# A change to a kernel

A Trainium2 kernel in Tile. Each change is traced through the code before it is run; then its result is given, and at the end why.

## The inputs

The reference program's inputs, by name, type and shape:

~~~text
x: float32 [1, 256, 64, 64]
L0_conv_Wq: float32 [256, 256]
L0_conv_Wk: float32 [256, 256]
L0_conv_Wv: float32 [256, 256]
L0_conv_Wout: float32 [256, 768]
L0_conv_bout: float32 [256]
L1_conv_w_in: float32 [256, 256]
L1_conv_b_in: float32 [256]
L1_conv_dw_w: float32 [256, 1, 3, 3]
L1_conv_dw_b: float32 [256]
L1_conv_ln_g: float32 [256]
L1_conv_ln_b: float32 [256]
L1_conv_w_off: float32 [256, 144]
L1_conv_b_off: float32 [144]
L1_conv_w_mask: float32 [256, 72]
L1_conv_b_mask: float32 [72]
L1_conv_w_out: float32 [256, 256]
L1_conv_b_out: float32 [256]
L1_conv_bn_g: float32 [256]
L1_conv_bn_b: float32 [256]
L1_conv_bn_mean: float32 [256]
L1_conv_bn_var: float32 [256]
L2_attn_wq_w: float32 [256, 256]
L2_attn_wq_b: float32 [256]
L2_attn_wk_w: float32 [256, 256]
L2_attn_wk_b: float32 [256]
L2_attn_wv_w: float32 [256, 256]
L2_attn_wv_b: float32 [256]
L2_attn_wo_w: float32 [256, 256]
L2_attn_wo_b: float32 [256]
L2_attn_wg_w: float32 [1, 1024]
L2_attn_wg_b: float32 [1]
L2_attn_kv_norm_scale: float32 [1, 8, 1, 32, 32]
L2_attn_qk_norm_scale: float32 [1, 8, 1]
L2_ffn_router_w: float32 [8, 256]
L2_ffn_w1: float32 [8, 256, 256]
L2_ffn_b1: float32 [8, 256]
L2_ffn_w2: float32 [8, 256, 256]
L2_ffn_b2: float32 [8, 256]
L3_attn_Wq: float32 [256, 256]
L3_attn_bq: float32 [256]
L3_attn_Wk: float32 [256, 256]
L3_attn_bk: float32 [256]
L3_attn_Wv: float32 [256, 256]
L3_attn_bv: float32 [256]
L3_ffn_Wg: float32 [256, 8]
L3_ffn_bg: float32 [8]
L3_ffn_W1: float32 [8, 256, 1024]
L3_ffn_b1: float32 [8, 1024]
L3_ffn_W2: float32 [8, 1024, 256]
L3_ffn_b2: float32 [8, 256]
~~~

## The kernel

This version passes the check below. Parts that the changes do not touch are left out, as marked.

~~~python
from contextlib import ExitStack
import numpy as np
import concourse.bass as bass
import concourse.tile as tile
from concourse import mybir
from concourse.ap import dram_disjoint_views
from concourse.masks import make_identity
F32 = mybir.dt.float32
BF16 = mybir.dt.bfloat16
I32 = mybir.dt.int32
AF = mybir.ActivationFunctionType
ALU = mybir.AluOpType
AX = mybir.AxisListType
PSUM = bass.MemoryType.PSUM
DRAM = bass.MemoryType.DRAM
P = 128
C = 256
HW = 64
N = HW * HW
NT = N // P
NB = 512
NBLK = N // NB
TPB = NB // P
NH = 8
D = C // NH
NE = 8
# ... lines 27 to 29 left out
HH = HW // 2
# ... lines 31 to 33 left out
TR, TCOL = 8, 16
HC = TCOL // 2
NU = HW // HC
# ... lines 37 to 39 left out
MT = 2 * P
NTILE = 2 * N // MT + NE - 1
MOST = NTILE - 3
NI = MT // P
CX = C + 4
LAG = 2
PP = {}
# ... lines 47 to 53 stand in the diff
NPP = _at
PR = {}
_at = 0
for _name, _n in [
    ("b_omp", 3 * GP), ("b_in", C),
    ("b_qkv2", 3 * C), ("qk_scale", NH), ("wg_b", 1), ("wo_b", C),
    ("bv3", C), ("bg3", NE),
    ("ln_g", C), ("ln_b", C), ("b_om", 3 * GP),
]:
    PR[_name] = slice(_at, _at + _n)
    _at += _n
NPR = _at
def bc(ap, axis, n):
    ap = ap.unsqueeze(axis)
    shape = list(ap.shape)
    shape[axis] = n
    return ap.to_broadcast(shape)
class Net:
    def __init__(self, tc, A):
        self.tc, self.nc, self.A = tc, tc.nc, A
        self.w = {}
        self.r = {}
    def constants(self, pool):
        nc = self.nc
        self.ident = pool.tile([P, P], F32, tag="ident", name="ident")
        make_identity(nc, self.ident)
        self.ones_row = pool.tile([1, P], F32, tag="ones_row", name="ones_row")
        nc.gpsimd.memset(self.ones_row, 1.0)
# ... lines 82 to 87 stand in the diff
        nc.gpsimd.memset(self.grp, 0.125)
        nc.gpsimd.affine_select(out=self.grp, in_=self.grp, pattern=[[-8, 16], [0, 8]], base=0,
                                channel_multiplier=1, compare_op=ALU.is_ge, fill=0.0)
        nc.gpsimd.affine_select(out=self.grp, in_=self.grp, pattern=[[8, 16], [0, 8]], base=7,
                                channel_multiplier=-1, compare_op=ALU.is_ge, fill=0.0)
# ... lines 93 to 101 left out
    def rows(self, pool, first, last):
        lo, hi = PR[first].start, PR[last].stop
        pr = pool.tile([P, hi - lo], F32, tag=f"pr_{first}", name="pr", bufs=1)
        self.nc.scalar.dma_start(out=pr, in_=self.A["pr"][lo:hi].partition_broadcast(P))
        for name, at in PR.items():
            if lo <= at.start and at.stop <= hi:
                self.r[name] = pr[:, at.start - lo : at.stop - lo]
    def par(self, name, i=0, n=1):
        at = PP[name].start + i
        return self.pp[:, at : at + n]
    def row(self, name):
        return self.r[name]
    def mm(self, out, pairs):
        for i, (lhsT, rhs) in enumerate(pairs):
            self.nc.tensor.matmul(out, lhsT, rhs, start=(i == 0), stop=(i == len(pairs) - 1))
# ... lines 117 to 123 left out
    def group_norm(self, x, dst):
        nc, tc = self.nc, self.tc
        with tc.tile_pool(name="gn", bufs=1) as pool:
            mv = pool.tile([P, 2, 2], F32, tag="mv", name="gn_mv")
# ... lines 128 to 140 left out
        with tc.tile_pool(name="gn_ps", bufs=1, space=PSUM) as ps:
# ... lines 142 to 153 left out
    def layer_norm(self, pool, x, out, eps, on_act=False):
        stats, root, scales, apply = self.norm_parts(pool, x, out, eps, on_act)
        stats(range(x.shape[1]))
        root()
        r, shift = scales()
        apply()
        return r, shift
    def norm_parts(self, pool, x, out, eps, on_act):
# ... lines 162 to 164 left out
        room = lambda nm, *more: pool.tile([P, TPB] + list(more), F32, tag=nm, name=nm)[:, :n]
        st, mv = room("ln_st", 6), room("ln_mv", 2)
        got = {}
        def stats(tiles):
            for i in tiles:
                nc.vector.bn_stats(st[:, i, :], x[:, i, :])
# ... lines 171 to 178 stand in the diff
            shift = got["shift"] = room("ln_shift") if on_act else None
            if on_act:
                nc.vector.scalar_tensor_tensor(shift, mv[:, :, 0], -1.0, r, ALU.mult, ALU.mult)
            return r, shift
        def apply():
            r, shift = got["r"], got["shift"]
            for i in range(n):
                if on_act:
                    nc.scalar.activation(to(i), x[:, i, :], AF.Identity, bias=shift[:, i : i + 1], scale=r[:, i : i + 1])
                else:
                    nc.vector.tensor_scalar(to(i), x[:, i, :], mv[:, i, 0:1], r[:, i : i + 1], ALU.subtract, ALU.mult)
        return stats, root, scales, apply
    def to_channels(self, ps_pool, tag, src, dst, *more, on_act=False):
        nc = self.nc
        for k in range(2):
            ps = ps_pool.tile([P, NB], F32, tag=tag, name="tr_ps")
            for i in range(TPB):
                for z, a in enumerate((src,) + more):
                    nc.tensor.matmul(ps[:, i * P : (i + 1) * P], a[:, i, k * P : (k + 1) * P], self.ident, is_transpose=True,
                                     start=(i == 0 and z == 0), stop=(i == TPB - 1 and z == len(more)))
            if k == 0 or on_act:
                nc.scalar.copy(dst[:, k, :], ps)
            else:
                nc.vector.tensor_copy(dst[:, k, :], ps)
    def consts0(self, pool):
# ... lines 204 to 209 left out
        self.gate = pool.tile([P, TR, HW + 1], F32, tag="gate", name="gate")
        nc.gpsimd.memset(self.gate, 1.0)
        nc.gpsimd.memset(self.gate[:, :, 0:1], 0.0)
    def masks0(self, pool, tmp):
# ... lines 214 to 245 left out
            at = tmp.tile([P, 10 * TR], F32, tag="at", name="m_at", bufs=2)[:, : n * w].rearrange("p (n w) -> p n w", n=n)
# ... lines 247 to 250 left out
        for ws, nr, n in ((32, 2, 10), (16, 1, 14)):
            rows = tmp.tile([P, 3, TR], F32, tag=f"rows{ws}", name="m_rows")
            cols = tmp.tile([P, 5, TCOL], F32, tag=f"cols{ws}", name="m_cols")
# ... lines 254 to 278 left out
        for ws, n, rows, halves in made:
# ... lines 280 to 284 left out
        for to, of in ((0, 0), (6, 4)):
            nc.gpsimd.tensor_copy(M[16][:, :, to : to + 2], bc(M[32][:, 1, of : of + 2], 1, 3))
        return M
    def layer0(self, xc, x, xd, done):
        nc, tc = self.nc, self.tc
        mom = self.mom
        with tc.tile_pool(name="l0", bufs=1) as pool, tc.tile_pool(name="l0d", bufs=1, space=DRAM) as dpool:
# ... lines 292 to 304 left out
            ):
# ... lines 306 to 309 left out
                with tc.tile_pool(name="l0m", bufs=1) as tmp, tc.manual_schedule(engines={ET.DVE, ET.Pool, ET.Activation}):
                    root = tmp.tile([P, 1], F32, tag="root", name="m_root")
# ... lines 312 to 314 left out
                    T = tpool.tile([P, HW + 1, HW + 1], F32, tag="T", name="l0_T")
# ... lines 316 to 367 left out
    def channels0(self, hf, y, dst, nb, base, ps, also=None):
        nc = self.nc
        blk = slice(nb * NB, (nb + 1) * NB)
        p = ps.tile([P, NB], F32, tag="qk", name="l0_qk_ps", bufs=3)
        cols = slice(base + hf * P, base + hf * P + P)
# ... lines 373 to 380 left out
        rows = T[:, 1:].rearrange("p (i r) x -> p i r x", r=TR)
        add = lambda o, a: nc.vector.tensor_tensor(o, o, a, ALU.add)
# ... lines 383 to 386 left out
        for go in rest:
# ... lines 388 to 400 left out
            kt4 = wp.tile([P, TPB, P], F32, tag="kt", name="l0_kt")
            ss = wp.tile([P, TPB, 4], F32, tag="ss", name="l0_ss")
            sq = wp.tile([P, TPB, 4, D], F32, tag="sq", name="l0_sq", bufs=1)
# ... lines 404 to 418 left out
        def values(nb, kt4, ss, ps_v):
            ts = slice(nb * TPB, (nb + 1) * TPB)
            vb = wp.tile([P, TPB, P], F32, tag="vb", name="l0_vb") if v is None else v[:, ts, :]
            nc.vector.reciprocal(ss, ss)
            for i, p in zip(range(0, TPB, 2), ps_v):
                vs = vb[:, i : i + 2, :].rearrange("p t (h c) -> p t h c", c=D)
                nc.vector.tensor_mul(vs, p, bc(ss[:, i : i + 2], 3, D))
            nc.sync.dma_start(out=vd[ts].rearrange("t p c -> p t c"), in_=vb)
            return kt4, vb
        def tiles(nb, kt4, vb):
            sums = [ps.tile([P, TPB, D], F32, tag="qk", name="l0_S_ps", bufs=3) for _ in range(2)]
            for i in range(TPB):
                for h in range(4):
                    for b, p in enumerate(sums):
                        half, hp = slice(b * HW, (b + 1) * HW), slice(h * D, (h + 1) * D)
                        self.mm(p[hp, i, :], [(kt4[half, i, hp], vb[half, i, hp])])
            for b, p in enumerate(sums):
                nc.scalar.copy(S[:, nb, b::2, :], p)
# ... lines 437 to 475 left out
        for go in behind:
# ... lines 477 to 489 left out
            pairs = pool.tile([P, NBLK, 4, D], F32, tag="pairs", name="l0_pairs")
# ... lines 491 to 502 left out
            def rows():
                ends, two = S[:, 0:8:7], S[:, 1:7:5]
                plus(ends, R[:, 0:5:4], R[:, 1:6:4])
                plus(two, R[:, 2:7:4], R[:, 3:8:4])
                plus(ends, ends, two)
                for i in range(1, 4):
                    plus(S[:, i], S[:, i - 1], R[:, i + 3])
                    plus(S[:, 7 - i], S[:, 8 - i], R[:, 4 - i])
                nc.sync.dma_start(out=fard[hf], in_=S)
# ... lines 512 to 558 left out
        for I in range(NBLK):
# ... lines 560 to 617 left out
    def region0(self, full, jobs, wp, ps, after, before=None):
# ... lines 619 to 622 left out
        heads = [(pair, j, slice((2 * pair + j) * D, (2 * pair + j + 1) * D)) for j in range(2) for pair in range(2)]
# ... lines 624 to 694 left out
        def scale():
            nc.vector.tensor_mul(o[:, 0, :], o[:, 0, :], rcp[0])
            if hf == 0:
                self.clear_list(I, o[:, 0, :], wp)
        cols = slice(I * NB, (I + 1) * NB)
# ... lines 700 to 708 left out
        def project(m):
            def go():
                p = ps.tile([P, NB], F32, tag="cx", name="l0_x_ps")
                self.mm(p, [(w["w_out0"][:, wi * 2 + hf, m * P : (m + 1) * P], o[:, wi, :]) for wi in range(3)])
                pv = p.rearrange("p (u r c) -> p u r c", u=NU, r=TR)
                xv = xs[:, m, :].rearrange("p (r u c) -> p u r c", r=TR, u=NU)
                nc.vector.tensor_add(xv, xv, pv)
                if hf == 1:
                    nc.vector.bn_stats(st[m][:, I, :], xs[:, m, :])
                if m == 1:
                    nc.sync.dma_start(out=xd.rearrange("m p n -> p m n")[:, :, cols], in_=xs)
            return go
# ... lines 721 to 732 left out
        with tc.tile_pool(name="l1", bufs=1) as pool:
# ... lines 734 to 767 left out
        for at in (0, VW - 2):
# ... lines 769 to 771 left out
        def values(b):
            vs = wp.tile([P, TPB, C], F32, tag="vs", name="l1_v", bufs=2)
            for i in range(0, TPB, 2):
                p = ps.tile([P, 2, C], F32, tag="acc", name="l1_v_ps", bufs=2)
                for j in range(2):
                    r = b * TPB + i + j
                    for kt in range(2):
                        for h in range(2):
                            nc.tensor.matmul(p[h * HW : (h + 1) * HW, j, :], y[:, kt, h, r + 1, 1 : HW + 1],
                                             w["w_in1"][:, kt, :], start=(kt == 0), stop=(kt == 1))
                nc.vector.tensor_add(vs[:, i : i + 2, :], p, bc(self.row("b_in"), 1, 2))
            for h in range(2):
                r0 = HH * h + b * TPB + 2
                nc.sync.dma_start(out=vt[2 : HW + 2, r0 : r0 + TPB, :], in_=vs[h * HW : (h + 1) * HW])
# ... lines 786 to 796 left out
        with self.tc.manual_schedule(engines={mybir.EngineType.PE}):
# ... lines 798 to 840 left out
        mv = wp.tile([P, R, 2], F32, tag="mv", name="l1_mv")
# ... lines 842 to 855 left out
        def norm():
            for r in range(R):
                nc.vector.bn_stats(st[:, r, :], f[r // 2][:, r % 2, :])
                nc.vector.bn_aggr(mv[:, r, :], st[:, r, :])
            rs = self.rstd(wp, mv[:, :, 1], 1e-5, "l1_rstd")
            for i in range(2):
                n.append(wp.tile([P, 2, C], F32, tag="n", name="l1_n"))
                for j in range(2):
                    r = 2 * i + j
                    nc.vector.tensor_scalar(n[i][:, j, :], f[i][:, j, :], mv[:, r, 0:1], rs[:, r : r + 1], ALU.subtract, ALU.mult)
        def turn(i):
            fT.append(wp.tile([P, 2, 2, P], F32, tag="fT", name="fT"))
            p = ps.tile([P, 2, 2, P], F32, tag="c", name="l1_c_ps")
            for j in range(2):
                for kt in range(2):
                    nc.tensor.transpose(p[:, kt, j, :], n[i][:, j, kt * P : (kt + 1) * P], self.ident)
            for kt in range(2):
                nc.scalar.activation(fT[i][:, kt], p[:, kt], AF.Gelu, bias=self.par("ln_b", kt), scale=self.par("ln_g", kt))
        def project(i):
            p = ps.tile([P, 2, 3 * GP], F32, tag="m", name="om_ps")
            for j in range(2):
                self.mm(p[:, j, :], [(fT[i][:, kt, j, :], w["w_om1p"][:, kt, :]) for kt in range(2)])
            nc.vector.tensor_add(om[:, 2 * i : 2 * i + 2, :], p, bc(self.row("b_omp"), 1, 2))
        call = lambda g, *a: lambda: g(*a)
# ... lines 880 to 908 left out
        def across():
            nc.gpsimd.tensor_tensor(ax, hx, bc(om[:, :, 2 * GP :], 2, 3), ALU.mult)
        def columns(kx):
            ks = slice(kx * K3, (kx + 1) * K3)
            tmp = wp.tile([P, R, 2, 3, K3], F32, tag="tmp", name="l1_tmp", bufs=1) if kx else None
# ... lines 914 to 920 left out
        def rows(dy):
            ts = [term(dy - ky, ky) for ky in range(3) if 0 <= dy - ky < 3]
            if len(ts) == 1:
                nc.gpsimd.tensor_copy(wg[:, :, dy], ts[0])
            else:
                nc.gpsimd.tensor_tensor(wg[:, :, dy], ts[0], ts[1], ALU.add)
            if len(ts) == 3:
                nc.gpsimd.tensor_tensor(wg[:, :, dy], wg[:, :, dy], ts[2], ALU.add)
        call = lambda g, *a: lambda: g(*a)
# ... lines 930 to 935 left out
        held = {}
# ... lines 937 to 959 left out
                pr = wp.tile([P, 5, NH, D], F32, tag="pr", name="l1_pr", bufs=3)
# ... lines 961 to 972 left out
        def project(i, aT, m):
            o = ps.tile([P, 2, 2, HW], F32, tag="o", name="l1_o_ps")
            self.mm(o.rearrange("p j h x -> p (j h x)"), [(w["w_out1"][:, kt, m * P : (m + 1) * P], aT[:, kt, :]) for kt in range(2)])
            sl = wp.tile([P, 2, 2, HW], F32, tag="sl", name="sl")
            nc.scalar.activation(sl, o, AF.Silu, bias=bn_t[:, m : m + 1], scale=bn_s[:, m : m + 1])
            xs = sx[:, m, :, 2 * i : 2 * i + 2].rearrange("p h r x -> p r h x")
            nc.vector.tensor_add(xs, xs, sl)
# ... lines 980 to 986 left out
        call = lambda g, *a: lambda: g(*a)
# ... lines 988 to 1013 left out
                        ps = ps_t.tile([P, 2, C], F32, tag="ps", name="pt_ps")
# ... lines 1015 to 1029 left out
        with tc.tile_pool(name="l1a_tok", bufs=4, space=PSUM) as ps:
# ... lines 1031 to 1091 left out
                at = wp.tile([P, T4, GP], F32, tag="at", name="at")
# ... lines 1093 to 1156 left out
    def attn2(self, t, S):
        nc, tc = self.nc, self.tc
        with tc.tile_pool(name="a2", bufs=1) as pool:
            A = {}
            A["qk"] = pool.tile([P, NT, 2 * C], F32, tag="qk", name="a2_qk")
            A["v"] = pool.tile([P, NT, C], F32, tag="v", name="a2_v")
            A["vT"] = pool.tile([P, 2, N], F32, tag="vT", name="a2_vT")
            for nm in ("sim", "gate", "fac"):
                A[nm] = pool.tile([P, 2, NT // 2, NH], F32, tag=nm, name=f"a2_{nm}")
            tri = self.triangle(pool)
            wg_bd = pool.tile([P, 2, P], F32, tag="wg_bd", name="wg_bd")
            self.kv_blocks(pool, None, wg_bd)
            ked = pool.tile([P, 2, D], F32, tag="ked", name="a2_ked")
            nc.sync.dma_start(out=ked, in_=self.A["kvn_ed"].rearrange("(m p d) -> p m d", p=P, d=D))
# ... lines 1171 to 1194 stand in the diff
            with (
                left,
                tc.tile_pool(name="a2x", bufs=2) as wp,
                tc.tile_pool(name="a2x_ps", bufs=1, space=PSUM) as ps,
            ):
                bank = lambda few=False: ps.tile([P, TPB * NE if few else NB], F32, tag="few" if few else "r", name="f_r_ps")
                def route(t0, T):
                    n = A["qk"][:, t0 : t0 + T, :].rearrange("p t c -> p (t c)")[:, : T * CX]
                    nT = A["v"][:, t0 : t0 + T, :].rearrange("p t c -> p (t c)").rearrange("p (a n) -> p a n", a=2)
                    return self.route_parts(t0, T, t, S, wp, n.rearrange("p (i c) -> p i c", c=CX), nT, bank)
# ... lines 1205 to 1211 left out
    def kv_blocks(self, pool, kv_bd, wg_bd):
        nc, A = self.nc, self.A
# ... lines 1214 to 1221 left out
        for h in range(4):
            hp = slice(h * D, (h + 1) * D)
            if kv_bd is not None:
                nc.vector.tensor_copy(kv_bd[hp, :, hp], kvd[hp])
            nc.vector.tensor_mul(wg_bd[hp, :, hp], kvd[hp], bc(wg[hp], 1, 2))
    def triangle(self, pool):
        nc = self.nc
        tri = pool.tile([P, P], F32, tag="tri", name="tri", bufs=1)
        nc.gpsimd.memset(tri, 1.0)
# ... lines 1231 to 1298 stand in the diff
        def product(ti):
            if ti % 8 == 0:
                banks.append(ps.tile([P, 8, 2, D], F32, tag=f"st{ti // 8}", name="a2_st_ps"))
            for m in range(2):
                for h in range(4):
                    hp, at = slice(h * D, (h + 1) * D), slice(m * P + h * D, m * P + (h + 1) * D)
                    nc.tensor.matmul(banks[-1][hp, ti % 8, m, :], A["v"][:, ti, at], A["qk"][:, ti, C + at.start : C + at.stop], start=True, stop=True)
            if ti % 4 == 3 or ti == NT - 2:
                lo = ti // 4 * 4
                nc.scalar.copy(st[:, lo + 1 : ti + 2], banks[-1][:, lo % 8 : ti % 8 + 1])
# ... lines 1309 to 1311 left out
    def attn2_fac(self, A):
        nc, tc = self.nc, self.tc
        ET = mybir.EngineType
        NS, L = NT // 2, 2 * P
# ... lines 1316 to 1319 left out
        ):
            states = self.attn2_states(A, ps)
            def beside(n):
                for go in states[:n]:
                    go()
                del states[:n]
# ... lines 1326 to 1328 left out
            nc.vector.tensor_reduce(seg, self.ident.rearrange("p (s h) -> p s h", h=NH), AX.X, ALU.add)
            nc.vector.tensor_reduce(hot, self.ident.rearrange("p (s h) -> p h s", h=NH), AX.X, ALU.add)
            nc.gpsimd.tensor_copy(hotT.rearrange("p (s h) -> p s h", h=NH), bc(self.ident[:NH, :NH], 1, NS))
            rows = ps.tile([P, 2, 2, P], F32, tag="rows", name="a2_rows")
            for j, nm in enumerate(("gate", "sim")):
                for a in range(2):
                    nc.tensor.transpose(rows[:, j, a, :], A[nm][:, a].rearrange("p s h -> p (s h)"), self.ident)
# ... lines 1336 to 1348 stand in the diff
                for j, f in enumerate(first):
# ... lines 1350 to 1357 stand in the diff
                nc.vector.tensor_reduce(out, z, AX.X, ALU.add)
                return out
            ends = pool.tile([P, 4], F32, tag="ends", name="a2_ends")
            nc.vector.tensor_reduce(ends[:, 0:1], g, AX.X, ALU.add)
            nc.vector.tensor_reduce(ends[:, 1:2], s, AX.X, ALU.max)
# ... lines 1363 to 1366 left out
            c2 = carry([ends[:, 0:1], ends[:, 1:2]], sums_and_tops, (0.0, -3e38), 8)
            mx = pool.tile([P, L + 1], F32, tag="mx", name="a2_mx")
            nc.vector.tensor_copy(mx[:, 0:1], c2[:, 1:2])
            nc.vector.tensor_tensor_scan(mx[:, 1:], s, s, c2[:, 1:2], ALU.max, ALU.max)
            far = pool.tile([P, L], F32, tag="far", name="a2_far")
            nc.scalar.activation(far, mx[:, 1:], AF.Exp, scale=-1.0, bias=c2[:, 1:2])
            nc.vector.tensor_sub(s, s, mx[:, 1:])
            nc.scalar.activation(s, s, AF.Exp)
            dec = pool.tile([P, L], F32, tag="dec", name="a2_dec")
            nc.vector.tensor_sub(dec, mx[:, :L], mx[:, 1:])
            nc.scalar.activation(dec, dec, AF.Exp)
# ... lines 1378 to 1395 stand in the diff
                nc.tensor.transpose(p[:, a, :], s[:, a * P : (a + 1) * P], self.ident)
            nc.vector.tensor_copy(A["fac"].rearrange("p a s h -> p a (s h)"), p)
    def attn2_sum(self, t, A, tri, ked, wp, ps, route):
        nc, w = self.nc, self.w
        ET = mybir.EngineType
        U = NT // 2
        qTs, sms, cTs, R = {}, {}, {}, {}
        room = lambda i: w["w_qkv2"].rearrange("p k n -> p (k n)")[:, i * NB : (i + 1) * NB].rearrange("p (m j n) -> p m j n", m=2, j=2)
        two = lambda u: slice(2 * u, 2 * u + 2)
        keys = lambda ti: A["qk"][:, ti, C:]
# ... lines 1406 to 1413 stand in the diff
                for j in range(2):
                    nc.tensor.transpose(p[:, m, j, :], A["qk"][:, 2 * u + j, m * P : (m + 1) * P], self.ident)
            qTs[u] = room(u % 2)
            nc.scalar.copy(qTs[u], p)
# ... lines 1418 to 1425 left out
                            nc.tensor.matmul(s[:, i, m, j, :], A["vT"][hp, m, (2 * u + j) * P : (2 * u + j + 1) * P], qTs[u][hp, m, j, :],
                                             start=True, stop=True)
# ... lines 1428 to 1454 left out
        def out(u):
            o = ps.tile([P, 2, C], F32, tag="o", name="a2_o_ps")
            for j in range(2):
                self.mm(o[:, j, :], [(cTs[u][:, kt, j, :], w["w_o2"][:, kt, :]) for kt in range(2)])
            nc.vector.tensor_add(t[:, two(u), :], t[:, two(u), :], o)
        def do(u, late, name, *args):
            r, odd = divmod(u - late - 2, 2)
            if not odd and 0 <= r < U // 2:
                if r not in R:
                    R[r] = route(r * TPB, TPB)
# ... lines 1465 to 1479 stand in the diff
                do(u, 2, "move", range(0, 2))
                do(u, 4, "find")
                do(u, 4, "weigh")
# ... lines 1483 to 1486 left out
                if 0 < u <= U:
                    out(u - 1)
                do(u, -1, "stats", range(0, 2))
# ... lines 1490 to 1502 left out
    def attn2_any(self, t):
        nc, tc, w = self.nc, self.tc, self.w
        with tc.tile_pool(name="a2", bufs=1) as pool:
            ctxt = pool.tile([P, NT, C], F32, tag="ctxt", name="ctxt")
            sim = pool.tile([P, NT, NH], F32, tag="sim", name="sim")
            gate = pool.tile([P, NT, NH], F32, tag="gate", name="gate")
# ... lines 1509 to 1514 left out
            ):
                for b in range(NBLK):
                    tiles = slice(b * TPB, (b + 1) * TPB)
# ... lines 1518 to 1527 left out
    def attn2_chunks(self, t, ctxt, sim, gate):
        nc, tc, w, A = self.nc, self.tc, self.w, self.A
        with (
            tc.tile_pool(name="a2c", bufs=1) as pool,
            tc.tile_pool(name="a2w", bufs=2) as wp,
            tc.tile_pool(name="a2_ps", bufs=2, space=PSUM) as ps,
            tc.tile_pool(name="a2_psz", bufs=2, space=PSUM) as ps_z,
        ):
# ... lines 1536 to 1538 left out
            wg_bd = pool.tile([P, 2, P], F32, tag="wg_bd", name="wg_bd")
# ... lines 1540 to 1543 left out
            for b in range(NBLK):
                tiles = slice(b * TPB, (b + 1) * TPB)
                n = wp.tile([P, TPB, C], F32, tag="n", name="a2_n", bufs=1)
                self.layer_norm(wp, t[:, tiles, :], n, 1e-5)
                nT = wp.tile([P, 2, NB], F32, tag="nT", name="a2_nT", bufs=1)
# ... lines 1549 to 1554 left out
                        nc.vector.tensor_add(qkv[:, i, lo:hi], p, self.row("b_qkv2")[:, lo:hi])
                q, k = qkv[:, :, 0:C], qkv[:, :, C : 2 * C]
                tmp = wp.tile([P, TPB, 2 * C], F32, tag="tmp", name="a2_tmp", bufs=1)
# ... lines 1558 to 1560 left out
                nc.vector.tensor_mul(sim[:, tiles, :], sim[:, tiles, :], bc(self.row("qk_scale"), 1, TPB))
                kv = qkv[:, :, C:]
                sq = wp.tile([P, TPB, 2 * C], F32, tag="tmp", name="a2_sq", bufs=1)
                nc.scalar.activation(sq, kv, AF.Square)
                ss = wp.tile([P, TPB, 2 * NH], F32, tag="ss", name="a2_ss")
# ... lines 1566 to 1571 left out
                vT = wp.tile([P, 2, NB], F32, tag="vT", name="a2_vT", bufs=1)
# ... lines 1573 to 1582 left out
                nc.vector.tensor_scalar(g, g, self.row("wg_b"), 0.0, ALU.add, ALU.max)
# ... lines 1584 to 1588 left out
                    before = wp.tile([P, 2, P], F32, tag="before", name="a2_before")
# ... lines 1590 to 1631 left out
            gs = pool.tile([NH, N], F32, tag="gs", name="a2s_gs")
# ... lines 1633 to 1658 left out
        self.before = pool.tile([P, P], F32, tag="before", name="before")
# ... lines 1660 to 1678 left out
        part = self.xs[k * N : (k + 1) * N, :].rearrange("(p a) c -> p a c", p=P)
# ... lines 1680 to 1709 left out
        part = self.route_parts(t0, T, t, S, wp, n, nT, bank)
# ... lines 1711 to 1719 left out
        L = S["L"]
        wr = self.w["w_r2" if L == 2 else "w_g3"]
        tiles = slice(t0, t0 + T)
        small = lambda p: p[:, : T * NE].rearrange("p (i e) -> p i e", e=NE)
        flat = lambda a: a.rearrange("p i e -> p (i e)")
        room = lambda nm, *lead: wp.tile([P] + list(lead) + [TPB, NE], F32, tag=nm, name=nm, bufs=1)
        stats, root, to_scales, apply = self.norm_parts(wp, t[:, tiles, :], n[:, :, :C], 1e-5, L == 2)
# ... lines 1727 to 1732 left out
        def norm():
            apply()
            nc.gpsimd.tensor_copy(n[:, :, C], self.out_row[:, tiles])
        def turn(k, on_act=False):
            p = bank()
            for i in range(T):
                nc.tensor.transpose(p[:, i * P : (i + 1) * P], n[:, i, k * P : (k + 1) * P], self.ident)
            (nc.scalar.copy if on_act or k == 0 else nc.vector.tensor_copy)(nT[:, k, :], p[:, : T * P])
# ... lines 1741 to 1799 left out
        ends = tl([NE], "ends")
        nc.vector.tensor_tensor_scan(ends, self.one.to_broadcast([P, NE]), cnt, 0.0, ALU.mult, ALU.add)
        last = tl([1], "last")
# ... lines 1803 to 1818 left out
        rows = tl([NE], "rows")
# ... lines 1820 to 1837 left out
                tc.tile_pool(name=f"f{S['L']}e", bufs=5 if S["L"] == 2 else 3) as wp,
                tc.tile_pool(name=f"f{S['L']}e_ps", bufs=1, space=PSUM) as ps,
# ... lines 1840 to 1847 left out
        nc, A = self.nc, self.A
        L, tab = S["L"], S["tab"]
# ... lines 1850 to 1869 left out
        def turn(x):
            p = ps.tile([P, 2, MT], F32, tag="x", name="f_x_ps", bufs=2)
            for k in range(2):
                for i in range(NI):
                    nc.tensor.transpose(p[:, k, i * P : (i + 1) * P], x[:, i, k * P : (k + 1) * P], self.ident)
            xT = wp.tile([P, 2, MT], F32, tag="xT", name="f_xT")
            nc.vector.tensor_copy(xT, p)
            return xT
# ... lines 1878 to 1950 left out
        tiles = list(tiles)
        nc.scalar.activation(wp.tile([P, 1], F32, tag="g", name="f_gelu", bufs=1), self.one, AF.Gelu)
# ... lines 1953 to 1977 left out
        part = t[:, b * TPB : (b + 1) * TPB, :]
        for r in range(2):
            nc.vector.tensor_tensor(part, part, y[:, r], ALU.add)
    def moe_state(self, pool, L=2):
# ... lines 1982 to 1988 left out
        with tc.tile_pool(name=f"f{L}", bufs=1) as pool:
# ... lines 1990 to 1997 left out
                    nT = wp.tile([P, 2, NB], F32, tag="nT", name="f_nT")
# ... lines 1999 to 2043 left out
                room = lambda: wp.tile([P, TPB * CX + 2 * NB], F32, tag="room", name="f_room")
# ... lines 2045 to 2061 left out
                def norm(b):
                    mv, r = norms.pop(b)
                    nc.vector.reciprocal(r, r)
                    shift = wp.tile([P, TPB], F32, tag="n_shift", name="a3_shift")
                    nc.vector.scalar_tensor_tensor(shift, mv[:, :, 0], -1.0, r, ALU.mult, ALU.mult)
                    for i in range(TPB):
                        nc.scalar.activation(places(b, i), t[:, b * TPB + i, :], AF.Identity, bias=shift[:, i : i + 1], scale=r[:, i : i + 1])
                places = lambda b, i: vs[:, 2 * b + i // 2, 2 * (i % 2) : 2 * (i % 2) + 2, :].rearrange("p s c -> p (s c)")
                def turn(b, k):
                    if k == 0:
                        kss[b] = wp.tile([P, 2, 8, P], F32, tag="ks", name="a3_ks", bufs=1)
                    p = bank()
                    for i in range(TPB):
                        nc.tensor.matmul(p[:, i * P : (i + 1) * P], places(b, i)[:, k * P : (k + 1) * P], self.ident, is_transpose=True,
                                         start=(i == 0), stop=(i == TPB - 1))
                    nc.scalar.copy(kss[b][:, :, 2 * k : 2 * k + 2, :], p.rearrange("p (r s n) -> p r s n", r=2, s=2))
# ... lines 2078 to 2117 left out
                    kt = wp.tile([P, 8, P], F32, tag="kt", name="a3_kt", bufs=4)
# ... lines 2119 to 2272 left out
        with tc.tile_pool(name="a3", bufs=1) as pool:
            nT = pool.tile([P, 2, N], F32, tag="nT", name="a3_nT")
# ... lines 2275 to 2334 left out
    def run(self, x, out):
        tc, nc = self.tc, self.nc
        with tc.tile_pool(name="const", bufs=1) as cpool, ExitStack() as left:
# ... lines 2338 to 2353 left out
            with tc.tile_pool(name="tok", bufs=1) as tpool:
# ... lines 2355 to 2359 left out
                with tc.tile_pool(name="moe", bufs=1, side="right") as mpool:
                    S = self.moe_state(mpool)
# ... lines 2362 to 2376 left out
        with self.tc.tile_pool(name="flag_ps", bufs=1, space=PSUM) as ps:
# ... lines 2378 to 2388 left out
    def general(self, flag, xd, out):
        tc, nc = self.tc, self.nc
        up = nc.values_load(flag[0:1, 0:1])
# ... lines 2392 to 2413 left out
def lay_out(i):
    i = {k: np.asarray(v) for k, v in i.items()}
    cat = np.concatenate
    cols = lambda a: a.reshape(-1, P).T
    w_om = cat([i["L1_conv_w_off"], i["L1_conv_w_mask"]], 1)
    b_om = cat([i["L1_conv_b_off"], i["L1_conv_b_mask"]])
    at = np.arange(2 * GP).reshape(NH, PT, 2).transpose(2, 1, 0).reshape(-1)
    by_point = cat([at, 2 * GP + np.arange(GP).reshape(NH, PT).T.reshape(-1)])
    split = lambda w: w.reshape(NE, -1, P, w.shape[-1]).transpose(0, 2, 1, 3).reshape(NE * P, -1)
    first = lambda w, b: cat([split(w), b.reshape(NE, -1, P).transpose(0, 2, 1).reshape(NE * P, -1)], 1)
    second = lambda w, b: cat([split(w), np.repeat(b, P, 0)], 1)
    a = {
# ... lines 2426 to 2443 left out
        "f2_w1": first(i["L2_ffn_w1"], i["L2_ffn_b1"]),
        "f2_w2": second(i["L2_ffn_w2"], i["L2_ffn_b2"]),
        "f3_w1": first(i["L3_ffn_W1"], i["L3_ffn_b1"]),
        "f3_w2": second(i["L3_ffn_W2"], i["L3_ffn_b2"]),
    }
    dw = i["L1_conv_dw_w"].reshape(2, P, PT).transpose(1, 0, 2).reshape(P, 2 * PT)
    pp = {
        "bout0": cols(i["L0_conv_bout"]), "dw_w": dw, "dw_b": cols(i["L1_conv_dw_b"]),
# ... lines 2452 to 2458 stand in the diff
        "ln_g": i["L1_conv_ln_g"], "ln_b": i["L1_conv_ln_b"],
        "b_om": b_om, "b_omp": b_om[by_point],
        "b_qkv2": cat([i["L2_attn_wq_b"], i["L2_attn_wk_b"], i["L2_attn_wv_b"]]),
        "qk_scale": i["L2_attn_qk_norm_scale"].reshape(-1), "wg_b": i["L2_attn_wg_b"],
        "bv3": i["L3_attn_bv"], "bg3": i["L3_ffn_bg"], "b_in": i["L1_conv_b_in"], "wo_b": i["L2_attn_wo_b"],
    }
    a["pr"] = cat([pr[k] for k in PR])
    return {k: np.ascontiguousarray(v) for k, v in a.items()}
def kernel(**inputs):
# ... lines 2468 to 2472 left out
    A = {}
    feed = {}
    for name, a in arrays.items():
        A[name] = nc.dram_tensor(f"in_{name}", a.shape, mybir.dt.from_np(a.dtype), kind="ExternalInput").ap()
# ... lines 2477 to 2482 left out
~~~

## The check

Each version is built for the chip and then run in the instruction-level simulator with its race detector on. The run must end, and the outputs must be finite and agree with the reference within bounds. A version can fail by a data race, a semaphore race, a deadlock, NaN or inf, wrong values, a read of memory that it has not written, or a refusal by the build. The simulator fills memory that was never written with NaN and refuses most reads of bytes that still belong to an earlier tile. Tile gives a tile its slot at its first write; tiles of one tag take their slots in the order in which the code first writes them, while other ready work may be reordered; a deadlock over slots is found when the kernel is built. The race detector takes semaphore waits and drains, with what follows from them, as order. Queue order serves between TensorE's matmuls and transposes, except in the row-tile case below; on another engine it does not order a compute instruction's write after an earlier compute instruction's read, whatever the distance. It also counts as data races, when nothing orders them, two engines on one PSUM bank and 32-partition quadrant, reads included; two matmuls from different row tiles of one tiling mode into one bank and quadrant; and two Pool instructions in which different Q7 cores both read or both write the same 16 partitions, the cores being counted from each operand's start partition. A wait on an engine's compute instruction covers its earlier compute instructions. Most reads of SBUF or PSUM bytes last written under another tensor's name are refused, padding included.

## Change 1, to the kernel above

~~~diff
--- before.py
+++ after.py
@@ -47,7 +47,7 @@
 _at = 0
 for _name, _n in [
     ("bout0", 2), ("dw_w", 18), ("dw_b", 2), ("ln_g", 2), ("ln_b", 2), ("b_out", 2), ("bn_g", 2), ("bn_b", 2), ("bn_mean", 2),
-    ("bn_var", 2), ("bq3", 2), ("bk3", 2),
+    ("bn_var", 2), ("bq3", 2), ("bk3", 2), ("bv2", 2),
 ]:
     PP[_name] = slice(_at, _at + _n)
     _at += _n
@@ -82,6 +82,8 @@
         self.one = pool.tile([P, 1], F32, tag="one", name="one")
         nc.gpsimd.memset(self.one, 1.0)
         self.ones_col = self.one
+        self.eps = pool.tile([P, 1], F32, tag="eps", name="eps")
+        nc.gpsimd.memset(self.eps, 1e-5)
         self.flags = pool.tile([P, 3], F32, tag="flags", name="flags")
         self.mom = pool.tile([P, 2, 2], F32, tag="mom", name="mom")
         self.grp = pool.tile([P, 16, 8], F32, tag="grp", name="grp")
@@ -171,8 +173,8 @@
                 nc.vector.bn_aggr(mv[:, i, :], st[:, i, :])
         def root():
             r = got["r"] = room("ln_rstd")
-            nc.vector.tensor_scalar_add(r, mv[:, :, 1], eps)
-            nc.scalar.activation(r, r, AF.Sqrt)
+            assert eps == 1e-5
+            nc.scalar.activation(r, mv[:, :, 1], AF.Sqrt, bias=self.eps[:, 0:1])
         def scales():
             r = got["r"]
             nc.vector.reciprocal(r, r)
@@ -1171,24 +1173,13 @@
             dif = pool.tile([P, 2, D], F32, tag="dif", name="a2_dif")
             nc.vector.tensor_tensor(dif, ked, bc(ked[:, :, 0], 2, D), ALU.not_equal)
             nc.vector.tensor_reduce(self.flags[:, 1:2], dif.rearrange("p m d -> p (m d)"), AX.X, ALU.max)
+            part = pool.tile([P, 4], F32, tag="part", name="a2_part")
+            nc.vector.tensor_reduce(part, self.ident.rearrange("p (h d) -> p h d", d=D), AX.X, ALU.add)
             with (
                 tc.tile_pool(name="a2w", bufs=2) as wp,
                 tc.tile_pool(name="a2_ps", bufs=2, space=PSUM) as ps,
             ):
-                self.rows(wp, "b_qkv2", "b_qkv2")
-                stages = [self.attn2_project(b, t, A, wg_bd, wp, ps) for b in range(NBLK)]
-                go = lambda b, *names: [stages[b][nm]() for nm in names if 0 <= b < NBLK]
-                with tc.manual_schedule(engines={mybir.EngineType.PE}):
-                    go(0, "norm", "turn")
-                    for b in range(-1, NBLK):
-                        go(b + 2, "norm")
-                        go(b + 1, 0)
-                        go(b, "turn_v", "lengths")
-                        go(b + 1, 1, 2)
-                        go(b, "sims")
-                        go(b + 1, 3)
-                        go(b + 2, "turn")
-                        go(b, "gates")
+                self.attn2_project(t, A, wg_bd, part, wp, ps)
             left = ExitStack()
             A["st"] = left.enter_context(tc.tile_pool(name="a2s", bufs=1)).tile([P, NT, 2, D], F32, tag="st", name="a2_st")
             self.attn2_fac(A)
@@ -1231,68 +1222,157 @@
         nc.gpsimd.affine_select(out=tri, in_=tri, pattern=[[1, P]], base=0, channel_multiplier=-1,
                                 compare_op=ALU.is_ge, fill=0.0)
         return tri
-    def attn2_project(self, b, t, A, wg_bd, wp, ps):
+    def attn2_project(self, t, A, wg_bd, part, wp, ps):
         nc, w = self.nc, self.w
-        tiles = slice(b * TPB, (b + 1) * TPB)
-        pairs = slice(2 * b, 2 * b + 2)
+        ET = mybir.EngineType
         heads = lambda x: x.rearrange("p t (h d) -> p t h d", d=D)
-        of = lambda nm: A[nm].rearrange("p a s h -> p s a h")[:, pairs]
         by_tile = lambda x: x.rearrange("p (s a) h -> p s a h", a=2)
-        q, k, v = A["qk"][:, tiles, 0:C], A["qk"][:, tiles, C:], A["v"][:, tiles, :]
-        vT = A["vT"][:, :, b * NB : (b + 1) * NB]
-        room = lambda: wp.tile([P, TPB, C], F32, tag="room", name="a2_room", bufs=3)
+        tiles = lambda b: slice(b * TPB, (b + 1) * TPB)
+        of = lambda nm, b: A[nm].rearrange("p a s h -> p s a h")[:, 2 * b : 2 * b + 2]
+        q, k, v = (lambda b: A["qk"][:, tiles(b), 0:C]), (lambda b: A["qk"][:, tiles(b), C:]), (lambda b: A["v"][:, tiles(b), :])
+        vT = lambda b: A["vT"][:, :, b * NB : (b + 1) * NB]
+        room = lambda nm: wp.tile([P, TPB, C], F32, tag=nm, name="a2_" + nm, bufs=1)
+        few = ps.tile([P, 2, 4, TPB, NH], F32, tag="few", name="a2_few", bufs=1)
+        qk_bias = wp.tile([P, 2 * C], F32, tag="qk_bias", name="a2_qk_bias", bufs=1)
+        nc.scalar.dma_start(out=qk_bias, in_=self.A["pr"][PR["b_qkv2"].start :][: 2 * C].partition_broadcast(P))
         held = {}
-        def norm():
-            held["n"] = wp.tile([P, TPB, C], F32, tag="n", name="a2_n", bufs=1)
-            self.layer_norm(wp, t[:, tiles, :], held["n"], 1e-5, on_act=True)
-        def turn():
-            held["nT"] = wp.tile([P, 2, NB], F32, tag="nT", name="a2_nT", bufs=1)
-            self.to_channels(ps, "a", held["n"], held["nT"], on_act=True)
-        def project(i):
-            ti, nT = b * TPB + i, held["nT"]
-            for dst, lo, hi in ((A["qk"][:, ti, :], 0, 2 * C), (A["v"][:, ti, :], 2 * C, 3 * C)):
-                p = ps.tile([P, hi - lo], F32, tag="b", name="a2_qkv_ps", bufs=4)
-                self.mm(p, [(nT[:, kt, i * P : (i + 1) * P], w["w_qkv2"][:, kt, lo:hi]) for kt in range(2)])
-                nc.vector.tensor_add(dst, p, self.row("b_qkv2")[:, lo:hi])
-        def lengths():
-            ss = wp.tile([P, 2, TPB, NH], F32, tag="ss", name="a2_ss")
-            for j, x in ((1, v), (0, k)):
-                sq = room()
-                nc.scalar.activation(sq, x, AF.Square)
-                nc.vector.tensor_reduce(ss[:, j], heads(sq), AX.X, ALU.add)
-            held["tmp"] = room()
-            nc.gpsimd.tensor_tensor(held["tmp"], q, k, ALU.mult)
-            nc.vector.tensor_scalar_max(ss, ss, 1e-24)
-            nc.scalar.activation(ss, ss, AF.Sqrt)
-            held["r"] = wp.tile([P, TPB, NH], F32, tag="r", name="a2_r")
-            nc.vector.tensor_mul(held["r"], ss[:, 0], ss[:, 1])
-            nc.vector.reciprocal(held["r"], held["r"])
-        def sims():
-            sim = wp.tile([P, TPB, NH], F32, tag="sim", name="a2_simt")
-            nc.vector.tensor_reduce(sim, heads(held["tmp"]), AX.X, ALU.add)
-            nc.vector.tensor_tensor(of("sim"), by_tile(sim), bc(bc(self.row("qk_scale"), 1, 2), 1, 2), ALU.mult)
-        def turn_v():
-            self.to_channels(ps, "a", v, vT, on_act=True)
-        def gates():
-            u = room()
+        def of_block(b):
+            if b not in held:
+                rows = []
+                held[b] = {"rows": rows, "few": few[:, b % 2]}
+                held[b].update(zip(("stats", "root", "scales", "apply"), self.norm_parts(wp, t[:, tiles(b), :], rows, 1e-5, True)))
+            return held[b]
+        def turn(b):
+            h = held[b]
+            h["nT"] = wp.tile([P, 2, NB], F32, tag="nT", name="a2_nT", bufs=2)
+            for m in range(2):
+                p = ps.tile([P, NB], F32, tag="a", name="tr_ps")
+                for i in range(TPB):
+                    nc.tensor.transpose(p[:, i * P : (i + 1) * P], h["rows"][i][:, m * P : (m + 1) * P], self.ident)
+                nc.scalar.copy(h["nT"][:, m, :], p)
+        def values(b):
+            h = held[b]
+            h["sq"] = wp.tile([P, 2, NB], F32, tag="sq", name="a2_sq", bufs=1)
+            for m in range(2):
+                p = ps.tile([P, NB], F32, tag="a", name="a2_v_ps")
+                self.mm(p, [(w["w_qkv2"][:, kt, 2 * C + m * P : 2 * C + (m + 1) * P], h["nT"][:, kt, :]) for kt in range(2)])
+                nc.scalar.activation(vT(b)[:, m, :], p, AF.Identity, bias=self.par("bv2", m))
+                nc.scalar.activation(h["sq"][:, m, :], p, AF.Square, bias=self.par("bv2", m))
+        def value_lengths(b):
+            h = held[b]
+            for i in range(TPB):
+                for m in range(2):
+                    nc.tensor.matmul(h["few"][:, 0, i, 4 * m : 4 * m + 4], h["sq"][:, m, i * P : (i + 1) * P], part, start=True, stop=True)
+        def value_rows(b):
+            for i in range(0, TPB, 2):
+                p = ps.tile([P, 2, C], F32, tag="a", name="a2_vb_ps")
+                for j in range(2):
+                    for m in range(2):
+                        nc.tensor.transpose(p[:, j, m * P : (m + 1) * P], vT(b)[:, m, (i + j) * P : (i + j + 1) * P], self.ident)
+                nc.scalar.copy(v(b)[:, i : i + 2, :], p)
+        def project(b, which):
+            for i in which:
+                p = ps.tile([P, 2 * C], F32, tag="b", name="a2_qkv_ps", bufs=3)
+                self.mm(p, [(held[b]["nT"][:, kt, i * P : (i + 1) * P], w["w_qkv2"][:, kt, : 2 * C]) for kt in range(2)])
+                nc.vector.tensor_add(A["qk"][:, b * TPB + i, :], p, qk_bias)
+        def squares(b):
+            held[b]["ksq"] = room("u")
+            nc.scalar.activation(held[b]["ksq"], k(b), AF.Square)
+        def across(b, half):
+            h = held[b]
+            if half == 0:
+                h["dot"] = room("dot")
+            at = slice(2 * half, 2 * half + 2)
+            nc.gpsimd.tensor_tensor(h["dot"][:, at], q(b)[:, at], k(b)[:, at], ALU.mult)
+        def lengths(b):
+            h = held[b]
+            nc.vector.tensor_reduce(h["few"][:, 1], heads(h["ksq"]), AX.X, ALU.add)
+            nc.vector.tensor_scalar_max(h["few"][:, 0:2], h["few"][:, 0:2], 1e-24)
+            h["kl"] = wp.tile([P, TPB, NH], F32, tag="kl", name="a2_kl", bufs=2)
+            nc.scalar.activation(h["few"][:, 0], h["few"][:, 0], AF.Sqrt)
+            nc.scalar.activation(h["kl"], h["few"][:, 1], AF.Sqrt)
+        def sims(b):
+            h = held[b]
+            nc.vector.tensor_reduce(h["few"][:, 2], heads(h["dot"]), AX.X, ALU.add)
+            nc.vector.tensor_tensor(of("sim", b), by_tile(h["few"][:, 2]), bc(bc(self.row("qk_scale"), 1, 2), 1, 2), ALU.mult)
+        def inverse(b):
+            h = held[b]
+            h["r"] = wp.tile([P, TPB, NH], F32, tag="r", name="a2_r", bufs=2)
+            nc.vector.tensor_mul(h["few"][:, 0], h["few"][:, 0], h["kl"])
+            nc.vector.reciprocal(h["r"], h["few"][:, 0])
+        def mixes(b):
+            h = held[b]
+            h["u"] = room("u")
             for i in range(0, TPB, 2):
                 p = ps.tile([P, 2, 2, P], F32, tag="u", name="a2_u_ps")
                 for j in range(2):
                     for m in range(2):
-                        self.mm(p[:, j, m, :], [(vT[:, m, (i + j) * P : (i + j + 1) * P], wg_bd[:, m, :])])
-                nc.vector.tensor_mul(u[:, i : i + 2, :], p.rearrange("p t m c -> p t (m c)"), k[:, i : i + 2, :])
-            g = wp.tile([P, TPB, NH], F32, tag="g", name="a2_g")
-            nc.vector.tensor_reduce(g, heads(u), AX.X, ALU.add)
-            nc.vector.tensor_mul(g, g, held["r"])
-            nc.vector.tensor_scalar(g, g, self.row("wg_b"), 0.0, ALU.add, ALU.max)
-            nc.vector.tensor_mul(g, g, g)
-            nc.vector.tensor_scalar_add(g, g, 1e-5)
-            nc.scalar.copy(of("gate"), by_tile(g))
-            nc.vector.tensor_mul(g, g, held["r"])
-            nc.gpsimd.tensor_tensor(heads(k), heads(k), bc(g, 3, D), ALU.mult)
-        call = lambda i: lambda: project(i)
-        return {"norm": norm, "turn": turn, "lengths": lengths, "sims": sims, "turn_v": turn_v, "gates": gates,
-                **{i: call(i) for i in range(TPB)}}
+                        self.mm(p[:, j, m, :], [(vT(b)[:, m, (i + j) * P : (i + j + 1) * P], wg_bd[:, m, :])])
+                nc.vector.tensor_mul(h["u"][:, i : i + 2, :], p.rearrange("p t m c -> p t (m c)"), k(b)[:, i : i + 2, :])
+        def mixed(b):
+            nc.vector.tensor_reduce(held[b]["few"][:, 3], heads(held[b]["u"]), AX.X, ALU.add)
+        def gates(b):
+            h = held[b]
+            g, r = h["few"][:, 3], h["r"]
+            nc.vector.tensor_mul(g, g, r)
+            up = wp.tile([P, TPB, NH], F32, tag="up", name="a2_up", bufs=2)
+            nc.vector.tensor_scalar(up, g, self.row("wg_b"), 0.0, ALU.add, ALU.max)
+            nc.vector.scalar_tensor_tensor(g, g, self.row("wg_b"), up, ALU.add, ALU.mult)
+            nc.vector.tensor_scalar_add(of("gate", b), by_tile(g), 1e-5)
+            gr = wp.tile([P, TPB, NH], F32, tag="gr", name="a2_gr", bufs=2)
+            nc.vector.scalar_tensor_tensor(gr, g, 1e-5, r, ALU.add, ALU.mult)
+            nc.gpsimd.tensor_tensor(heads(k(b)), heads(k(b)), bc(gr, 3, D), ALU.mult)
+        def bias(b):
+            nc.gpsimd.tensor_tensor(t[:, tiles(b), :], t[:, tiles(b), :], bc(self.row("wo_b"), 1, TPB), ALU.add)
+        def norm(b):
+            n = room("n")
+            held[b]["rows"] += [n[:, i, :] for i in range(TPB)]
+            held[b]["scales"]()
+            held[b]["apply"]()
+        with self.tc.manual_schedule(engines={ET.PE, ET.DVE, ET.Activation, ET.Pool}):
+            for b in range(2):
+                of_block(b)["stats"](range(TPB))
+                held[b]["root"]()
+            norm(0)
+            turn(0)
+            values(0)
+            norm(1)
+            for b in range(NBLK):
+                last = b == NBLK - 1
+                project(b, (0, 1))
+                across(b, 0)
+                if b > 0:
+                    mixes(b - 1)
+                if b + 1 < NBLK:
+                    turn(b + 1)
+                if b + 2 < NBLK:
+                    of_block(b + 2)["stats"](range(2))
+                project(b, (2, 3))
+                across(b, 1)
+                if b > 0:
+                    mixed(b - 1)
+                squares(b)
+                value_lengths(b)
+                if b > 0:
+                    inverse(b - 1)
+                    gates(b - 1)
+                value_rows(b)
+                if b + 1 < NBLK:
+                    values(b + 1)
+                if b + 2 < NBLK:
+                    held[b + 2]["stats"](range(2, TPB))
+                    held[b + 2]["root"]()
+                lengths(b)
+                if last:
+                    mixes(b)
+                if b + 2 < NBLK:
+                    norm(b + 2)
+                sims(b)
+                bias(b)
+                if last:
+                    mixed(b)
+                    inverse(b)
+                    gates(b)
     def attn2_states(self, A, ps):
         nc = self.nc
         st, banks = A["st"], []
@@ -1336,13 +1416,13 @@
             gs_ = pool.tile([P, 2, L], F32, tag="gs_", name="a2_gs_")
             nc.vector.tensor_copy(gs_, rows.rearrange("p j a n -> p j (a n)"))
             g, s = gs_[:, 0, :], gs_[:, 1, :]
-            def carry(ends, scan, first, fill):
+            def carry(ends, scan, first, fill, wait=lambda: None):
                 R = pool.tile([P, len(ends), NS], F32, tag="R", name="a2_R")
                 for j, e in enumerate(ends):
                     nc.vector.tensor_scalar(R[:, j, :], seg, e, None, ALU.mult)
                 p = ps.tile([NH, len(ends), NS], F32, tag="c8", name="a2_c8")
-                beside(fill)
                 self.mm(p.rearrange("p j s -> p (j s)"), [(hot, R.rearrange("p j s -> p (j s)"))])
+                wait()
                 c = pool.tile([NH, len(ends), NS], F32, tag="c", name="a2_c")
                 nc.vector.tensor_copy(c, p)
                 x = pool.tile([NH, len(first), NS + 1], F32, tag="x", name="a2_x")
@@ -1350,8 +1430,8 @@
                     nc.vector.memset(x[:, j, 0:1], f)
                 scan(x[:, :, 1:], c)
                 p = ps.tile([P, len(first), NS], F32, tag="back", name="a2_back")
-                beside(1)
                 self.mm(p, [(hotT, x[:, :, 0:NS])])
+                beside(fill)
                 z = pool.tile([P, len(first), NS], F32, tag="z", name="a2_z")
                 nc.vector.tensor_tensor(z, p, bc(seg, 1, len(first)), ALU.mult)
                 out = pool.tile([P, len(first)], F32, tag=f"out{len(first)}", name="a2_carry")
@@ -1378,18 +1458,18 @@
             gs = pool.tile([P, L], F32, tag="gs", name="a2_gs")
             nc.vector.tensor_tensor_scan(gs, one.to_broadcast([P, L]), g, c2[:, 0:1], ALU.mult, ALU.add)
             nc.vector.tensor_scalar_add(gs, gs, 1e-5)
+            upto = pool.tile([P, L], F32, tag="upto", name="a2_upto")
             tot = pool.tile([P, L], F32, tag="tot", name="a2_tot")
             nc.vector.tensor_tensor_scan(tot, dec, s, 0.0, ALU.mult, ALU.add)
             c1 = carry([tot[:, L - 1 : L], far[:, L - 1 : L]],
                        lambda x, c: nc.vector.tensor_tensor_scan(x[:, 0, :], c[:, 1, :], c[:, 0, :], 0.0, ALU.mult, ALU.add),
-                       (0.0,), 12)
+                       (0.0,), 12, lambda: nc.vector.reciprocal(upto, gs))
             nc.vector.scalar_tensor_tensor(tot, far, c1[:, 0:1], tot, ALU.mult, ALU.add)
             nc.vector.tensor_scalar_add(tot, tot, 1e-5)
             nc.vector.reciprocal(tot, tot)
             nc.vector.tensor_mul(s, s, tot)
             nc.scalar.activation(s, s, AF.Silu)
-            nc.vector.reciprocal(gs, gs)
-            nc.vector.scalar_tensor_tensor(s, s, 1.0, gs, ALU.add, ALU.mult)
+            nc.vector.scalar_tensor_tensor(s, s, 1.0, upto, ALU.add, ALU.mult)
             beside(len(states))
             p = ps.tile([P, 2, P], F32, tag="fac", name="a2_fac_ps")
             for a in range(2):
@@ -1406,8 +1486,6 @@
         def scale(u):
             qh = A["qk"][:, two(u), 0:C].rearrange("p t (h d) -> p t h d", d=D)
             nc.gpsimd.tensor_tensor(qh, qh, bc(A["fac"][:, :, u, :], 3, D), ALU.mult)
-        def bias(u):
-            nc.gpsimd.tensor_tensor(t[:, two(u), :], t[:, two(u), :], bc(self.row("wo_b"), 1, 2), ALU.add)
         def turn(u):
             p = ps.tile([P, 2, 2, P], F32, tag="r", name="a2_qT_ps")
             for m in range(2):
@@ -1465,15 +1543,12 @@
                 R[r][name](*args)
         with self.tc.manual_schedule(engines={ET.PE, ET.DVE, ET.Activation, ET.Pool}):
             scale(0)
+            turn(0)
             scale(1)
-            bias(0)
-            turn(0)
             scores(0)
-            for u in range(2, U):
-                scale(u)
-                bias(u - 1)
-            bias(U - 1)
             for u in range(U + 6):
+                if u + 2 < U:
+                    scale(u + 2)
                 if u + 1 < U:
                     turn(u + 1)
                 do(u, 1, "norm")
@@ -2452,7 +2527,7 @@
         "ln_g": cols(i["L1_conv_ln_g"]), "ln_b": cols(i["L1_conv_ln_b"]), "b_out": cols(i["L1_conv_b_out"]),
         "bn_g": cols(i["L1_conv_bn_g"]), "bn_b": cols(i["L1_conv_bn_b"]),
         "bn_mean": cols(i["L1_conv_bn_mean"]), "bn_var": cols(i["L1_conv_bn_var"]),
-        "bq3": cols(i["L3_attn_bq"]), "bk3": cols(i["L3_attn_bk"]),
+        "bq3": cols(i["L3_attn_bq"]), "bk3": cols(i["L3_attn_bk"]), "bv2": cols(i["L2_attn_wv_b"]),
     }
     a["pp"] = cat([pp[k] for k in PP], 1)
     pr = {
~~~

### Trace

1. Hunks in order.
- PP gains `("bv2", 2)`, so `NPP` grows by 2.
- `self.eps`, a [P,1] tile, is memset to 1e-5.
- `root` becomes one ScalarE Sqrt with `bias=self.eps`.
- `attn2` gains `part` [P,4] and makes one `attn2_project` call.
- `attn2_project` is rewritten. Its own SBUF tags are n, u, dot, sq, qk_bias, nT, kl, r, up, gr. PSUM tags are a (2), b (3), u (2), few (1).
- `carry` moves `beside(fill)`, drops `beside(1)` and gains `wait`.
- `upto` replaces the in-place reciprocal of `gs`.
- `attn2_sum` loses `bias`, and `scale` moves into the loop.
- `lay_out` adds `bv2`.

2. Parameters. `cols(i["L2_attn_wv_b"])` is 256 values reshaped to (2,128) and transposed, giving [128,2], which matches `("bv2", 2)`. `a["pp"]` is concatenated over the keys of PP, so the order agrees. The load of `self.pp` is left out; `bq3` and `bk3` live in the same tile and serve layer 3. `self.par("bv2", m)` is [P,1], a legal bias.

3. `root`. The old form was var+eps, then Sqrt. The new one is Sqrt(1·var + eps), which is func(scale·in+bias). `r` is now first written by ScalarE, then inverted in place by VectorE in `scales`. `self.eps` is filled in `constants`. The assert holds for every printed call (all 1e-5); unprinted callers cannot be read.

4. `rows` is passed as `out` while it is an empty list. Can `to(i)` take a list? `to` is defined in lines 162-164, left out. Its mere existence as a helper fits more than one kind of `out`, but does not prove it. `held[b]["rows"] += [...]` extends the same list object in place, so `apply` sees four entries by then, and `turn` indexes `h["rows"][i]` as [P,C]. This stays a small residual risk of a build error.

5. PSUM room. a: 2 × [P,512]; b: 3; u: 2; few: 2·4·4·8 = 256 fp32 = 1 KiB, padded to one bank. The total is 2+3+2+1 = 8, as the old a 2 + b 4 + u 2 = 8.

6. SBUF in `a2w`. Old: n 4 KiB, nT 4, room 12, bias row 3 = 23 KiB. New: n 4, nT 8, u 4, dot 4, sq 4, qk_bias 2 = 26 KiB. The small tiles shrink slightly. The growth is about 3 KiB; the full total with const, tok and moe cannot be formed from the print.

7. Values. `values`: lhsT is w_qkv2[:,kt,512+128m:...], rhs is nT[:,kt,:] of 512 columns, out [128,512], one bank. Adding `bv2` per partition gives v transposed. `Square` with the same bias gives its squares. `part[p,h]` is the row sum of the identity over head h, so it is 1 where p//32 = h. `value_lengths` then gives [128 tokens, 4] at heads 4m..4m+3. `value_rows` transposes back into `v(b)`. All agree with the former results.

8. Does any VectorE instruction take two PSUM tensors? The Trainium skill's PSUM page says that a second PSUM input reads as zeros.
- `tensor_mul(few0, few0, kl)`: kl is SBUF.
- sims: few2 with the qk_scale row in SBUF.
- gates: `tensor_mul(g, g, r)` with r in SBUF; `scalar_tensor_tensor(g, g, wg_b, up, ...)` with up in SBUF; `gr` from g and r.
- mixes: p with k in SBUF.
None has two. Pool touches only q, k, dot, gr, t and wo_b, all in SBUF, so the ban on PSUM for GpSimd is kept. All PSUM writes are fp32.

9. Gate algebra. Let x = g·r + wg_b. `up` = max(x,0), and (g+wg_b)·up = max(x,0)². gate = that + 1e-5, and gr = (that+1e-5)·r. This is the old formula.

10. `few` across blocks. Block 0 uses half 0, block 1 half 1, block 2 half 0. In iteration 2, `value_lengths(2)` writes half 0; block 0's last use was `gates(0)` in iteration 1. At b=1 the matmuls with `start=True` run between `mixed(0)` and `gates(0)`, in the same bank. Do they destroy few[:,0,3]? The PSUM page states that `first_mm` clears only bits and that unwritten bytes keep their data, readable by VectorE and ScalarE. Each matmul there is a complete group, so nothing is left to accumulate. Slots 0 and 1 are both written before `tensor_scalar_max` reads `few[:, 0:2]`; slots 2 and 3 are written by their reductions before they are read.

11. Bank conflicts on `few`. TensorE, ScalarE and VectorE all touch it. It is one tensor, and Tile serializes any same-bank pair of two engines within a tensor. In program order at b=1: mixed(0) on VectorE, value_lengths(1) on TensorE, inverse(0) on VectorE, lengths(1) on VectorE then ScalarE. The waits point backwards only, so that tracker closes the suspicion.

12. Single-buffer tags.
- u at b=1: `mixes(0)` writes u, `mixed(0)` reads it, `squares(1)` takes the slot, `lengths(1)` reads it, and at b=2 `mixes(1)` takes it. At b=7: mixed(6), squares(7), lengths(7), mixes(7), mixed(7). No overlap.
- dot: `across(b,0/1)`, then `sims(b)` before the next `across`.
- sq: `value_lengths(b)` precedes `values(b+1)`.
- n: `turn(b+1)` precedes `norm(b+2)`; at the start turn(0) precedes norm(1).

13. Double buffers. `nT`: `turn(b+1)` takes the slot of b-1, whose last project was in the previous iteration, while `project(b,(2,3))` still reads nT(b). `ln_st`, `ln_mv`: blocks 0 and 1 fill both; `stats(2)` at b=0 takes block 0's, whose `norm(0)` is already written. kl(b) lives until `inverse(b)` in the next iteration, before `lengths(b+2)`. Every release precedes the next claim in each engine's fixed order.

14. Could the four manual queues lock? At b=1 TensorE runs project, mixes(0), turn(2), project, value_lengths(1), value_rows, values(2). turn(2) needs norm(2), written by ScalarE at b=0. value_lengths(1) needs sq from values(1) at b=0. PSUM tags a, b and u are each emptied by the instructions right behind their producers. No instruction needs a later one.

15. In-place updates. `gates(b)` scales k on Pool after across, squares and mixes of b. `bias(b)` adds wo_b to t block b after stats(b) and norm(b), so the norm is unbiased, and before `out` adds. `wo_b` must be loaded before `attn2_project`; printed `attn2` loads no row but b_qkv2, and `qk_scale` and `wg_b`, its neighbours in PR, are already used there. The load itself is left out. `bc(...,1,TPB)` gives [P,4,C].

16. `attn2_fac`. `upto` is written by `wait()` inside the c1 carry after `gs` has its 1e-5, and read by the last `scalar_tensor_tensor`. The c2 carry uses the empty default. Fillers now run 8 and 12; `beside(len(states))` flushes the rest before `fac`. The state copies and the carry matmuls share no bank by tag.

17. `attn2_sum`. scale(0), turn(0), scale(1), scores(0); at u=0 scale(2), turn(1); at u=13 scale(15), turn(14); at u=14 turn(15). Each turn follows its scale. Route r writes its norm into qk at u=2r+3; scale(2r+1) ran at u=2r-1, or before the loop for r=0.

18. Weighing. The riskiest new access is `few`, shared by three engines in one bank; it is closed by same-bank serialization within a tensor and by bits-only clearing. Residual doubts are the unseen `to`, the unseen SBUF total and the place of the `wo_b` load. No fault is found in the printed lines, so a pass is forecast.

Verdict before the run: it passes the check (chance of passing: 83 in 100).

### Result

The version passed the check.

## Why change 1 passed

A near version deadlocked:

~~~text
DeadlockException: Deadlock detected!
Tile ln_mv_16396 (needed by I-16398, InstBNStatsAggregate from kernel.py::173) is waiting for a slot of tag 'ln_mv' (without tag= or offset=, a tile's tag is its name) of pool 'a2w' (bufs=1); all of that tag's slots are held by ln_mv_16383.
If the tiles on a line above must be live at the same time, raise bufs= for their tag or give some of them another tag.
  line 2552, in kernel: with tile.TileContext(nc) as tc:
~~~

From that version to this one (the hunks that bear on the fault; 3 others are left out):

~~~diff
--- before.py
+++ after.py
@@ -1177,5 +1177,5 @@
             nc.vector.tensor_reduce(part, self.ident.rearrange("p (h d) -> p h d", d=D), AX.X, ALU.add)
             with (
-                tc.tile_pool(name="a2w", bufs=1) as wp,
+                tc.tile_pool(name="a2w", bufs=2) as wp,
                 tc.tile_pool(name="a2_ps", bufs=2, space=PSUM) as ps,
             ):
~~~

The place most easily broken is the opening of the manual schedule. `for b in range(2):` issues `stats` and `root` for blocks 0 and 1 before `norm(0)`, and `scales` in `norm(0)` still reads `mv[:, :, 0]` for the shift. Two `ln_mv` tiles are therefore live at once. `room` in `norm_parts` sets no `bufs`, so the tag takes the pool's count, and `tc.tile_pool(name="a2w", bufs=2) as wp` provides both slots.

With `bufs=1`, the message has `ln_mv_16396`, needed by an InstBNStatsAggregate, waiting for the slot held by `ln_mv_16383`. Those are likely blocks 1 and 0. VectorE's order is fixed, so the read that would free block 0's slot stands behind the blocked `bn_aggr`. `ln_st` is not named: its last reader is `bn_aggr`, inside `stats` itself.

In the loop `norm(b)` precedes the `stats` of block b+2: `norm(0)` and `norm(1)` stand before the loop, `norm(2)` in trip 0, and `stats` of block 4 in trip 2. Two slots suffice. The deciding rule, slots held until the last access under a fixed order, comes from the code and the message. The former kernel wrote each block's `layer_norm` through to `apply` before the next block's statistics.

On a chip. No chip run of this version is shown, and a pass in the simulator leaves that open.

The trace in hindsight. The forecast was right. Step 13 decided it: "blocks 0 and 1 fill both; `stats(2)` at b=0 takes block 0's, whose `norm(0)` is already written" rests on exactly the second slot that the near version lacked. Recounted: PSUM 2+3+2+1 = 8 banks; the listed tags 23 against 26 KiB; last `scale(15)` at u=13. Step 18 named `few` as the riskiest access rather than `ln_mv`, though step 13 had closed the latter. Step 4 (`to` taking a list), step 6 (the SBUF total) and step 15 (the load of `wo_b`) rested on left-out lines; the pass settles all three for the build and simulator.

To carry over. When a change starts the next block's statistics before the current block's last read in a manually ordered schedule, count the live tiles of each tag against its `bufs`, which is the pool's count where the tile sets no `bufs`, including tags made inside shared helpers.
